# A change to a kernel

A Trainium2 kernel in Tile. Each change is traced through the code before it is run; then its result is given, and at the end why.

## The inputs

The reference program's inputs, by name, type and shape:

~~~text
x: float32 [4, 32, 32, 16]
L0_conv_M: float32 [32, 32, 1, 32, 32, 1]
L0_conv_Wp: float32 [32, 32, 1, 32, 32, 1]
L0_conv_G: float32 [32, 32, 3, 3, 16, 16]
L1_conv_M: float32 [32, 32, 1, 32, 32, 1]
L1_conv_Wp: float32 [32, 32, 1, 32, 32, 1]
L1_conv_G: float32 [32, 32, 3, 3, 16, 16]
L2_conv_M: float32 [32, 32, 1, 32, 32, 1]
L2_conv_Wp: float32 [32, 32, 1, 32, 32, 1]
L2_conv_G: float32 [32, 32, 3, 3, 16, 16]
L3_conv_h0: float32 [16, 16, 1, 1]
L3_conv_numerators: float32 [4, 16, 16, 8, 8]
L3_conv_denumerator: float32 [16, 16, 8, 8]
~~~

## The kernel

This version passes the check below.

~~~python
from contextlib import ExitStack
import concourse.bass as bass
import concourse.tile as tile
from concourse import mybir
from concourse._compat import with_exitstack
F32 = mybir.dt.float32
F32R = mybir.dt.float32r
AF = mybir.ActivationFunctionType
ALU = mybir.AluOpType
AX = mybir.AxisListType
PSUM = bass.MemoryType.PSUM
DRAM = bass.MemoryType.DRAM
P = 128
B, C, S = 4, 16, 32
NBLK = 128
ROW = B * 34
SPAN = 31 * ROW + 3 * 34 + 32
GC = 8
NF = S * (S // 2 + 1)
FCH = [(f, min(P, NF - f)) for f in range(0, NF, P)]
PITCH = 40
HLEN = 8 + S * PITCH
TQ = 4
@with_exitstack
def conv_stack_kernel(ctx, tc, x, M, W, G, den, num, h0, cst, dft, idft, out):
    nc = tc.nc
    const = ctx.enter_context(tc.tile_pool(name="const", bufs=1))
    xp = ctx.enter_context(tc.tile_pool(name="xp", bufs=2))
    work = ctx.enter_context(tc.tile_pool(name="work", bufs=1))
    small = ctx.enter_context(tc.tile_pool(name="small", bufs=2))
    pp = ctx.enter_context(tc.tile_pool(name="patch", bufs=1))
    wp = ctx.enter_context(tc.tile_pool(name="wp", bufs=4))
    gp = ctx.enter_context(tc.tile_pool(name="gp", bufs=1))
    gs = ctx.enter_context(tc.tile_pool(name="gs", bufs=2))
    mp = ctx.enter_context(tc.tile_pool(name="mp", bufs=3))
    junkp = ctx.enter_context(tc.tile_pool(name="junk", bufs=1))
    dram = ctx.enter_context(tc.tile_pool(name="dram", bufs=1, space=DRAM))
    ps = ctx.enter_context(tc.tile_pool(name="ps", bufs=4, space=PSUM))
    def pair_psum():
        return ps.tile([P, 2, 512], F32, tag="pt", name="pt")
    def small_psum():
        return pair_psum()[:, 0, :]
    xs = xp.tile([P, B, NBLK], F32, tag="x", name="x")
    nc.sync.dma_start(out=xs, in_=x)
    cs = const.tile([P, 2, P], F32, name="cs")
    nc.scalar.dma_start(out=cs, in_=cst)
    ident, avg = cs[:, 0, :], cs[:, 1, :]
    ypad = const.tile([P, 3, 4, B, 34], F32, name="ypad")
    nc.gpsimd.memset(ypad, 0.0)
    zrow = const.tile([C, 3 * ROW], F32, name="zrow")
    nc.gpsimd.memset(zrow, 0.0)
    img = dram.tile([C, 3, 34, ROW], F32, name="img")
    for r in (0, 33):
        nc.scalar.dma_start(out=img[:, :, r, :], in_=zrow.rearrange("c (h x) -> c h x", h=3))
    hd = dram.tile([C, C, HLEN], F32, name="hd")
    def group_norm(xt):
        s = small.tile([P, B], F32, tag="s", name="s")
        nc.vector.tensor_reduce(s, xt, AX.X, ALU.add)
        pm = small_psum()
        nc.tensor.matmul(pm[:, :B], lhsT=avg, rhs=s, start=True, stop=True)
        mean = small.tile([P, B], F32, tag="mean", name="mean")
        nc.vector.tensor_copy(mean, pm[:, :B])
        xc = work.tile([P, B, NBLK], F32, tag="xc", name="xc")
        nc.vector.tensor_tensor(
            xc, xt, mean.unsqueeze(2).to_broadcast([P, B, NBLK]), ALU.subtract
        )
        sq = work.tile([P, B, NBLK], F32, tag="sq", name="sq")
        nc.vector.tensor_tensor(sq, xc, xc, ALU.mult)
        ss = small.tile([P, B], F32, tag="ss", name="ss")
        nc.vector.tensor_reduce(ss, sq, AX.X, ALU.add)
        pv = small_psum()
        nc.tensor.matmul(pv[:, :B], lhsT=avg, rhs=ss, start=True, stop=True)
        v = small.tile([P, B], F32, tag="v", name="v")
        nc.vector.tensor_scalar(v, pv[:, :B], 1e-5, None, ALU.add)
        r = small.tile([P, B], F32, tag="r", name="r")
        nc.scalar.activation(r, v, AF.Sqrt)
        ri = small.tile([P, B], F32, tag="ri", name="ri")
        nc.vector.reciprocal(ri, r)
        nc.vector.tensor_tensor(ri, ri, v, ALU.mult)
        nc.vector.tensor_tensor(r, r, ri, ALU.add)
        nc.vector.tensor_scalar(r, r, 0.5, None, ALU.mult)
        rstd = small.tile([P, B], F32, tag="rstd", name="rstd")
        nc.vector.reciprocal(rstd, r)
        y = work.tile([P, B, NBLK], F32, tag="y", name="y")
        nc.vector.tensor_tensor(
            y, xc, rstd.unsqueeze(2).to_broadcast([P, B, NBLK]), ALU.mult
        )
        return y
    def load_patches(y):
        yv = y.rearrange("p b (cc q) -> p cc b q", q=S)
        whole, hi, lo = (ypad[:, k, :, :, 1:33] for k in range(3))
        nc.vector.tensor_copy(whole, yv)
        nc.vector.tensor_copy(hi.bitcast(F32R), yv)
        nc.vector.tensor_tensor(lo, yv, hi, ALU.subtract)
        rows = img[:, :, 1:33, :].rearrange("c h (cc p) x -> p c h cc x", p=8)
        for p in range(8):
            (nc.sync, nc.scalar)[p % 2].dma_start(
                out=rows[p],
                in_=ypad[p * C : (p + 1) * C].rearrange("c h cc b x -> c h cc (b x)"),
            )
        flat = img.rearrange("c h r x -> c h (r x)")
        main = pp.tile([P, 34, B, 34], F32, tag="main", name="main")
        last = pp.tile([P, 34, B, 34], F32R, tag="last", name="last")
        jobs = [(main, 0, t * C, (t // 3) * ROW + t % 3) for t in range(8)]
        jobs += [(last.bitcast(F32), 1 + k % 2, k * C, 2 * ROW + 2) for k in range(8)]
        for n, (to, h, at, shift) in enumerate(jobs):
            (nc.sync, nc.scalar)[n % 2].dma_start(
                out=to[at : at + C].rearrange("c r b x -> c (r b x)")[:, :SPAN],
                in_=flat[:, h, shift : shift + SPAN],
            )
        return main, last
    def load_m(layer, part):
        mt = mp.tile([P, 8, P], F32, tag="mt", name="mt")
        nc.gpsimd.dma_start(out=mt, in_=M[layer][:, part])
        return mt
    def first_term(layer, xt, y):
        py = small_psum()
        for b in range(B):
            nc.tensor.transpose(py[:, bass.ts(b, P)], y[:, b, :], ident)
        yt = work.tile([P, 8, B, C], F32, tag="yt", name="yt")
        nc.vector.tensor_copy(yt, py.rearrange("k (b p c) -> k p b c", b=B, p=8))
        pf = small_psum()
        for pn in range(8):
            mt = load_m(layer, pn)
            for pm in range(8):
                nc.tensor.matmul(
                    pf[:, bass.ts(pn, B * C)],
                    lhsT=mt[:, pm, :],
                    rhs=yt[:, pm].rearrange("k b c -> k (b c)"),
                    start=(pm == 0),
                    stop=(pm == 7),
                )
        ft = work.tile([P, B, 8, C], F32, tag="ft", name="ft")
        nc.vector.tensor_copy(ft, pf.rearrange("k (p b c) -> k b p c", p=8, b=B))
        pb = small_psum()
        for b in range(B):
            nc.tensor.transpose(
                pb[:, bass.ts(b, P)], ft[:, b].rearrange("k p c -> k (p c)"), ident
            )
        xf = work.tile([P, B, NBLK], F32, tag="xf", name="xf")
        nc.vector.tensor_tensor(
            xf, xt, pb.rearrange("p (b n) -> p b n", b=B), ALU.add
        )
        return xf
    def load_g(layer, ch):
        g = gs.tile([P, GC, P], F32, tag="g", name="g")
        g9 = gp.tile([P, GC, P], F32, tag="g9", name="g9")
        cols = bass.ts(ch, GC * P)
        nc.scalar.dma_start(out=g.rearrange("r n m -> r (n m)"), in_=G[layer][:P, cols])
        for t in range(8):
            nc.scalar.dma_start(
                out=g9[t * C : (t + 1) * C].rearrange("r n m -> r (n m)"),
                in_=G[layer][P : P + C, cols],
            )
        mid = g[64 : 64 + C].rearrange("r n (p f) -> r (n p) f", f=C)
        nc.gpsimd.tensor_tensor(
            mid,
            mid,
            ident[64 : 64 + C, 64 : 64 + C].unsqueeze(1).to_broadcast([C, GC * 8, C]),
            ALU.subtract,
        )
        gn = gs.tile([P, GC, P], F32R, tag="gn", name="gn")
        nc.scalar.copy(gn, g9)
        for r in (32, 96):
            lo = gn[r : r + 32]
            nc.vector.tensor_tensor(lo, g9[r : r + 32], lo.bitcast(F32), ALU.subtract)
        return g, gn
    gt = {}
    def next_g(layer, ch):
        layer, ch = layer + ch // (NBLK // GC), ch % (NBLK // GC)
        if layer < 3 and (layer, ch) not in gt:
            gt[layer, ch] = load_g(layer, ch)
    def load_w(layer, blk):
        cc, q = divmod(blk, S)
        wt = wp.tile([P, 2, S * S], F32, tag="w", name="w")
        src = W[layer][cc, :, q : q + 2, :].rearrange("p k m -> p (k m)")
        nc.sync.dma_start(
            out=wt.rearrange("p k m -> p (k m)"),
            in_=src.unsqueeze(1).to_broadcast([8, C, 2 * S * S]),
        )
        return wt
    def conv_layer(layer, xt, side=()):
        y = group_norm(xt)
        main, last = load_patches(y)
        xf = first_term(layer, xt, y)
        for _ in side:
            pass
        acc = work.tile([P, B, NBLK], F32, tag="acc", name="acc")
        jobs = [(blk, a) for blk in range(NBLK) for a in range(2)]
        wt = {}
        def main_taps(job, tiles, start):
            blk, a = job
            for t in range(4):
                nc.tensor.matmul(
                    tiles[t // 2][:, t % 2, :],
                    lhsT=gt[layer, blk // GC][0][:, blk % GC, :],
                    rhs=main[:, bass.ts(t % 2, 16), 2 * a + t // 2, :S],
                    start=start,
                    stop=not start,
                )
        def last_tap(job, tiles, start):
            blk, a = job
            for t in range(4):
                rows = slice(64 * (t % 2), 64 * (t % 2) + 64)
                nc.tensor.matmul(
                    tiles[t // 2][:, t % 2, :],
                    lhsT=gt[layer, blk // GC][1][rows, blk % GC, :],
                    rhs=last[rows, bass.ts(t % 2, 16), 2 * a + t // 2, :S],
                    start=start,
                    stop=not start,
                )
        def second_term(job, tiles):
            blk, a = job
            for t in range(2):
                junk = junkp.tile([P, S * S], F32, tag="junk", name="junk")
                nc.vector.scalar_tensor_tensor(
                    junk,
                    tiles[t].rearrange("p h m -> p (h m)"),
                    0.0,
                    wt[blk // 2][:, blk % 2, :],
                    ALU.min,
                    ALU.mult,
                    accum_out=acc[:, 2 * a + t, blk : blk + 1],
                )
        for one, two in zip(jobs[::2], jobs[1::2]):
            for blk, _ in (one, two):
                if blk % GC == 2:
                    next_g(layer, blk // GC + 1)
                if blk // 2 not in wt:
                    wt[blk // 2] = load_w(layer, blk // 2 * 2)
            p1 = [pair_psum() for _ in range(2)]
            main_taps(one, p1, True)
            p2 = [pair_psum() for _ in range(2)]
            last_tap(one, p1, False)
            last_tap(two, p2, True)
            main_taps(two, p2, False)
            second_term(one, p1)
            second_term(two, p2)
        xn = xp.tile([P, B, NBLK], F32, tag="x", name="x")
        nc.vector.tensor_tensor(xn, xf, acc, ALU.add)
        return xn
    def impulse_response():
        with tc.tile_pool(name="fs", bufs=1) as fs, tc.tile_pool(name="ft", bufs=1) as ft:
            table = fs.tile([65, 2, NF], F32, name="table")
            nc.sync.dma_start(out=table, in_=dft)
            a = fs.tile([65, 2 * P], F32, name="a")
            nc.sync.dma_start(out=a[:64], in_=den)
            nc.gpsimd.memset(a[64:65], 1.0)
            bn = fs.tile([64, 2 * P], F32, name="bn")
            nc.sync.dma_start(out=bn, in_=num)
            h0s = fs.tile([P, 2], F32, name="h0s")
            nc.sync.dma_start(out=h0s, in_=h0)
            hs = fs.tile([P, 2, HLEN], F32, name="hs")
            nc.gpsimd.memset(hs, 0.0)
            H = fs.tile([P, len(FCH), 2, 2 * P], F32, name="H")
            yield
            for ch, (f0, nf) in enumerate(FCH):
                pa, pb = small_psum(), small_psum()
                for ri in range(2):
                    cols = bass.ts(ri, 2 * P)
                    lhs = table[:, ri, f0 : f0 + nf]
                    nc.tensor.matmul(pa[:nf, cols], lhsT=lhs, rhs=a, start=True, stop=True)
                    nc.tensor.matmul(
                        pb[:nf, cols], lhsT=lhs[:64], rhs=bn, start=True, stop=True
                    )
                sa = ft.tile([P, 2, 2 * P], F32, tag="sa", name="sa")
                sb = ft.tile([P, 2, 2 * P], F32, tag="sb", name="sb")
                nc.scalar.copy(sa[:nf], pa[:nf].rearrange("p (r n) -> p r n", r=2))
                nc.scalar.copy(sb[:nf], pb[:nf].rearrange("p (r n) -> p r n", r=2))
                yield
                ar, ai, br, bi = sa[:nf, 0], sa[:nf, 1], sb[:nf, 0], sb[:nf, 1]
                hr, hi = H[:nf, ch, 0], H[:nf, ch, 1]
                d = ft.tile([P, 2 * P], F32, tag="d", name="d")[:nf]
                t = ft.tile([P, 2 * P], F32, tag="t", name="t")[:nf]
                mul = lambda o, u, w: nc.gpsimd.tensor_tensor(o, u, w, ALU.mult)
                mul(d, ar, ar)
                mul(t, ai, ai)
                nc.gpsimd.tensor_tensor(d, d, t, ALU.add)
                nc.vector.reciprocal(d, d)
                mul(hr, br, ar)
                mul(t, bi, ai)
                nc.gpsimd.tensor_tensor(hr, hr, t, ALU.add)
                mul(hr, hr, d)
                mul(hi, bi, ar)
                mul(t, br, ai)
                nc.gpsimd.tensor_tensor(hi, hi, t, ALU.subtract)
                mul(hi, hi, d)
                yield
            for half in range(2):
                ph = [small_psum(), small_psum()]
                for ch, (f0, nf) in enumerate(FCH):
                    for ri in range(2):
                        tb = ft.tile([P, 512], F32, tag="tb", name="tb", bufs=4)
                        nc.sync.dma_start(
                            out=tb[:nf], in_=idft[ri, f0 : f0 + nf, bass.ts(half, 512)]
                        )
                        for ij in range(2):
                            nc.tensor.matmul(
                                ph[ij],
                                lhsT=H[:nf, ch, ri, bass.ts(ij, P)],
                                rhs=tb[:nf],
                                start=(ch == 0 and ri == 0),
                                stop=(ch == len(FCH) - 1 and ri == 1),
                            )
                    yield
                for ij in range(2):
                    to = hs[:, ij, 8:].rearrange("p (q r) -> p q r", r=PITCH)
                    nc.scalar.copy(
                        to[:, bass.ts(half, 16), :S],
                        ph[ij].rearrange("p (q r) -> p q r", r=S),
                    )
                yield
            at = hs[:, :, 8]
            nc.vector.tensor_tensor(at, at, h0s, ALU.add)
            hv = hd.rearrange("(h j) i t -> h (j i) t", h=2)
            for ij in range(2):
                nc.sync.dma_start(out=hv[ij], in_=hs[:, ij, :])
            yield
    def load_toeplitz(k):
        t = tp.tile([P, C, TQ * PITCH], F32, tag="t", name="t")
        hv = hd.rearrange("j i t -> i j t")
        for p in range(8):
            at = 8 + k * TQ * PITCH - p
            (nc.sync, nc.scalar)[p % 2].dma_start(
                out=t[p * C : (p + 1) * C], in_=hv[:, :, at : at + TQ * PITCH]
            )
        return t
    next_g(0, 0)
    xs = conv_layer(0, xs, impulse_response())
    xs = conv_layer(1, xs)
    xs = conv_layer(2, xs)
    y3 = const.tile([P, 4, 31 + S, B], F32, name="y3")
    nc.gpsimd.memset(y3, 0.0)
    y = group_norm(xs)
    nc.vector.tensor_copy(
        y3[:, :, 31:, :], y.rearrange("p b (cc q) -> p cc q b", q=S)
    )
    xr = work.tile([P, 4, S, B], F32, tag="sq", name="xr")
    nc.scalar.copy(xr, xs.rearrange("p b (cc q) -> p cc q b", q=S))
    px = small_psum()
    for cc in range(4):
        nc.tensor.transpose(
            px[:, bass.ts(cc, P)], xr[:, cc].rearrange("p q b -> p (q b)"), ident
        )
    xo = work.tile([P, S, C], F32, tag="xo", name="xo")
    nc.scalar.copy(xo, px.rearrange("n (r j) -> n r j", j=C))
    tp = ctx.enter_context(tc.tile_pool(name="tp", bufs=3))
    po = small_psum()
    pov = po.rearrange("n (j r) -> n j r", j=C)
    for k in range(S // TQ):
        t = load_toeplitz(k)
        for q in range(TQ):
            dq = k * TQ + q
            for cc in range(4):
                nc.tensor.matmul(
                    pov[:, :, 8 * cc :],
                    lhsT=y3[:, cc, 31 - dq : 31 - dq + S, :].rearrange("p q b -> p (q b)"),
                    rhs=t[:, :, q * PITCH : q * PITCH + S - 8 * cc],
                    start=(dq == 0 and cc == 0),
                    stop=(dq == S - 1 and cc == 3),
                )
    nc.vector.tensor_tensor(xo, xo, pov.rearrange("n j r -> n r j"), ALU.add)
    nc.sync.dma_start(out=out, in_=xo)
def _tables():
    import numpy as np
    at = np.arange(P)
    same = (at[:, None] % C) // 2 == (at[None, :] % C) // 2
    cst = np.stack([np.eye(P), same / (16.0 * NBLK)], 1).astype(np.float32)
    kx, ky = (v.ravel() for v in np.meshgrid(np.arange(S // 2 + 1), np.arange(S), indexing="ij"))
    def phase(u, v):
        return 2 * np.pi * ((ky[None] * u[:, None] + kx[None] * v[:, None]) % S) / S
    u, v = (w.ravel() for w in np.meshgrid(np.arange(9), np.arange(9), indexing="ij"))
    inner = (u > 0) & (v > 0)
    ph = phase(u, v)
    dft = np.empty((65, 2, NF))
    for r, f in enumerate((np.cos(ph), -np.sin(ph))):
        dft[:64, r] = f[inner]
        dft[64, r] = f[~inner].sum(0)
    q, p = (w.ravel() for w in np.meshgrid(np.arange(S), np.arange(S), indexing="ij"))
    ph = phase(p, q).T
    w = (np.where((kx == 0) | (kx == S // 2), 1.0, 2.0) / (S * S))[:, None]
    idft = np.stack([w * np.cos(ph), -w * np.sin(ph)])
    return cst, dft.astype(np.float32), idft.astype(np.float32)
def kernel(**inputs):
    import numpy as np
    import concourse.bacc as bacc
    from concourse.bass_utils import run_bass_kernel_spmd
    cst, dft, idft = _tables()
    arrays = {
        "x": np.asarray(inputs["x"]).reshape(B, 4, 8, S, C).transpose(2, 4, 0, 1, 3).reshape(P, B, NBLK)
    }
    for i in range(3):
        m = np.asarray(inputs[f"L{i}_conv_M"]).reshape(4, 8, S, 4, 8, S)
        g = np.asarray(inputs[f"L{i}_conv_G"]).reshape(4, 8, S, 9, C, C)
        arrays[f"M{i}"] = m.transpose(3, 5, 1, 4, 0, 2).reshape(P, 8, 8, P)
        arrays[f"W{i}"] = np.asarray(inputs[f"L{i}_conv_Wp"]).reshape(4, 8, S, S * S)
        arrays[f"G{i}"] = g.transpose(3, 4, 0, 2, 1, 5).reshape(9 * C, NBLK * P)
    d = np.asarray(inputs["L3_conv_denumerator"]).transpose(2, 3, 1, 0)
    n = np.asarray(inputs["L3_conv_numerators"])[0].transpose(2, 3, 1, 0)
    arrays["den"], arrays["num"] = d.reshape(64, 2 * P), n.reshape(64, 2 * P)
    h0 = np.asarray(inputs["L3_conv_h0"]).reshape(C, C).T
    arrays["h0"] = h0.reshape(2, P).T
    arrays.update(cst=cst, dft=dft, idft=idft)
    nc = bacc.Bacc("TRN2", target_bir_lowering=False, num_devices=1)
    arrays = {f"in_{k}_dram": np.ascontiguousarray(v) for k, v in arrays.items()}
    t = {
        k: nc.dram_tensor(k, v.shape, mybir.dt.from_np(v.dtype), kind="ExternalInput").ap()
        for k, v in arrays.items()
    }
    t = {k[3:-5]: v for k, v in t.items()}
    out = nc.dram_tensor("out_0_dram", (P, S, C), F32, kind="ExternalOutput").ap()
    with tile.TileContext(nc) as tc:
        conv_stack_kernel(
            tc, t["x"], *([t[f"{k}{i}"] for i in range(3)] for k in "MWG"),
            t["den"], t["num"], t["h0"], t["cst"], t["dft"], t["idft"], out,
        )
    r = run_bass_kernel_spmd(nc, [arrays], core_ids=[0])
    got = r.results[0]["out_0_dram"].reshape(S, B, S, C)
    return np.ascontiguousarray(got.transpose(1, 2, 0, 3))
~~~

## The check

Each version is built for the chip and then run in the instruction-level simulator with its race detector on. The run must end, and the outputs must be finite and agree with the reference within bounds. A version can fail by a data race, a semaphore race, a deadlock, NaN or inf, wrong values, a read of memory that it has not written, or a refusal by the build. The simulator fills memory that was never written with NaN and refuses most reads of bytes that still belong to an earlier tile. Tile gives a tile its slot at its first write; tiles of one tag take their slots in the order in which the code first writes them, while other ready work may be reordered; a deadlock over slots is found when the kernel is built. The race detector takes semaphore waits and drains, with what follows from them, as order. Queue order serves between TensorE's matmuls and transposes, except in the row-tile case below; on another engine it does not order a compute instruction's write after an earlier compute instruction's read, whatever the distance. It also counts as data races, when nothing orders them, two engines on one PSUM bank and 32-partition quadrant, reads included; two matmuls from different row tiles of one tiling mode into one bank and quadrant; and two Pool instructions in which different Q7 cores both read or both write the same 16 partitions, the cores being counted from each operand's start partition. A wait on an engine's compute instruction covers its earlier compute instructions. Most reads of SBUF or PSUM bytes last written under another tensor's name are refused, padding included.

## Change 1, to the kernel above

~~~diff
--- before.py
+++ after.py
@@ -14,7 +14,7 @@
 B, C, S = 4, 16, 32
 NBLK = 128
 ROW = B * 34
-SPAN = 31 * ROW + 3 * 34 + 32
+SPAN = 15 * ROW + 3 * 34 + 32
 GC = 8
 NF = S * (S // 2 + 1)
 FCH = [(f, min(P, NF - f)) for f in range(0, NF, P)]
@@ -42,9 +42,9 @@
         return pair_psum()[:, 0, :]
     xs = xp.tile([P, B, NBLK], F32, tag="x", name="x")
     nc.sync.dma_start(out=xs, in_=x)
-    cs = const.tile([P, 2, P], F32, name="cs")
+    cs = const.tile([P, 2 * P + C], F32, name="cs")
     nc.scalar.dma_start(out=cs, in_=cst)
-    ident, avg = cs[:, 0, :], cs[:, 1, :]
+    ident, avg, mid = cs[:, :P], cs[:, P : 2 * P], cs[:, 2 * P :]
     ypad = const.tile([P, 3, 4, B, 34], F32, name="ypad")
     nc.gpsimd.memset(ypad, 0.0)
     zrow = const.tile([C, 3 * ROW], F32, name="zrow")
@@ -99,16 +99,21 @@
                 in_=ypad[p * C : (p + 1) * C].rearrange("c h cc b x -> c h cc (b x)"),
             )
         flat = img.rearrange("c h r x -> c h (r x)")
-        main = pp.tile([P, 34, B, 34], F32, tag="main", name="main")
-        last = pp.tile([P, 34, B, 34], F32R, tag="last", name="last")
-        jobs = [(main, 0, t * C, (t // 3) * ROW + t % 3) for t in range(8)]
-        jobs += [(last.bitcast(F32), 1 + k % 2, k * C, 2 * ROW + 2) for k in range(8)]
-        for n, (to, h, at, shift) in enumerate(jobs):
-            (nc.sync, nc.scalar)[n % 2].dma_start(
-                out=to[at : at + C].rearrange("c r b x -> c (r b x)")[:, :SPAN],
-                in_=flat[:, h, shift : shift + SPAN],
-            )
-        return main, last
+        ims = [
+            pp.tile([P, 16, B, 34], d, tag=f"im{k}", name=f"im{k}")
+            for k, d in enumerate((F32, F32, F32R))
+        ]
+        jobs = [(t // 4, 0, t % 4, t) for t in range(8)] + [(2, 1 + k % 2, k, 8) for k in range(4)]
+        n = 0
+        for half in range(2):
+            for im, h, at, tap in jobs:
+                at, shift = 64 * half + C * at, (16 * half + tap // 3) * ROW + tap % 3
+                (nc.sync, nc.scalar)[n % 2].dma_start(
+                    out=ims[im][at : at + C].bitcast(F32).rearrange("c r b x -> c (r b x)")[:, :SPAN],
+                    in_=flat[:, h, shift : shift + SPAN],
+                )
+                n += 1
+        return ims
     def load_m(layer, part):
         mt = mp.tile([P, 8, P], F32, tag="mt", name="mt")
         nc.gpsimd.dma_start(out=mt, in_=M[layer][:, part])
@@ -143,28 +148,28 @@
         )
         return xf
     def load_g(layer, ch):
-        g = gs.tile([P, GC, P], F32, tag="g", name="g")
+        ga = gs.tile([P, GC, P], F32, tag="ga", name="ga")
+        gb = gs.tile([P, GC, P], F32, tag="gb", name="gb")
         g9 = gp.tile([P, GC, P], F32, tag="g9", name="g9")
-        cols = bass.ts(ch, GC * P)
-        nc.scalar.dma_start(out=g.rearrange("r n m -> r (n m)"), in_=G[layer][:P, cols])
-        for t in range(8):
+        src = G[layer][:, bass.ts(ch, GC * P)]
+        for half in range(2):
+            rows = slice(64 * half, 64 * half + 64)
+            nc.scalar.dma_start(out=ga[rows].rearrange("r n m -> r (n m)"), in_=src[:64])
+            nc.scalar.dma_start(out=gb[rows].rearrange("r n m -> r (n m)"), in_=src[64:P])
+        for k in range(8):
             nc.scalar.dma_start(
-                out=g9[t * C : (t + 1) * C].rearrange("r n m -> r (n m)"),
-                in_=G[layer][P : P + C, cols],
+                out=g9[k * C : (k + 1) * C].rearrange("r n m -> r (n m)"), in_=src[P : P + C]
             )
-        mid = g[64 : 64 + C].rearrange("r n (p f) -> r (n p) f", f=C)
+        gv = gb.rearrange("r n (p f) -> r (n p) f", f=C)
         nc.gpsimd.tensor_tensor(
-            mid,
-            mid,
-            ident[64 : 64 + C, 64 : 64 + C].unsqueeze(1).to_broadcast([C, GC * 8, C]),
-            ALU.subtract,
+            gv, gv, mid.unsqueeze(1).to_broadcast([P, GC * 8, C]), ALU.subtract
         )
         gn = gs.tile([P, GC, P], F32R, tag="gn", name="gn")
         nc.scalar.copy(gn, g9)
         for r in (32, 96):
             lo = gn[r : r + 32]
             nc.vector.tensor_tensor(lo, g9[r : r + 32], lo.bitcast(F32), ALU.subtract)
-        return g, gn
+        return ga, gb, gn
     gt = {}
     def next_g(layer, ch):
         layer, ch = layer + ch // (NBLK // GC), ch % (NBLK // GC)
@@ -181,61 +186,38 @@
         return wt
     def conv_layer(layer, xt, side=()):
         y = group_norm(xt)
-        main, last = load_patches(y)
+        ims = load_patches(y)
         xf = first_term(layer, xt, y)
         for _ in side:
             pass
         acc = work.tile([P, B, NBLK], F32, tag="acc", name="acc")
-        jobs = [(blk, a) for blk in range(NBLK) for a in range(2)]
-        wt = {}
-        def main_taps(job, tiles, start):
-            blk, a = job
-            for t in range(4):
-                nc.tensor.matmul(
-                    tiles[t // 2][:, t % 2, :],
-                    lhsT=gt[layer, blk // GC][0][:, blk % GC, :],
-                    rhs=main[:, bass.ts(t % 2, 16), 2 * a + t // 2, :S],
-                    start=start,
-                    stop=not start,
-                )
-        def last_tap(job, tiles, start):
-            blk, a = job
-            for t in range(4):
-                rows = slice(64 * (t % 2), 64 * (t % 2) + 64)
-                nc.tensor.matmul(
-                    tiles[t // 2][:, t % 2, :],
-                    lhsT=gt[layer, blk // GC][1][rows, blk % GC, :],
-                    rhs=last[rows, bass.ts(t % 2, 16), 2 * a + t // 2, :S],
-                    start=start,
-                    stop=not start,
-                )
-        def second_term(job, tiles):
-            blk, a = job
-            for t in range(2):
+        for blk in range(NBLK):
+            if blk % GC == 2:
+                next_g(layer, blk // GC + 1)
+            if blk % 2 == 0:
+                wt = load_w(layer, blk)
+            for b in range(B):
+                pt = pair_psum()
+                for k, (w, im) in enumerate(zip(gt[layer, blk // GC], ims)):
+                    for half in range(2):
+                        rows = slice(64 * half, 64 * half + 64)
+                        nc.tensor.matmul(
+                            pt[:, half, :],
+                            lhsT=w[rows, blk % GC, :],
+                            rhs=im[rows, :, b, :S],
+                            start=k == 0,
+                            stop=k == 2,
+                        )
                 junk = junkp.tile([P, S * S], F32, tag="junk", name="junk")
                 nc.vector.scalar_tensor_tensor(
                     junk,
-                    tiles[t].rearrange("p h m -> p (h m)"),
+                    pt.rearrange("p h m -> p (h m)"),
                     0.0,
-                    wt[blk // 2][:, blk % 2, :],
+                    wt[:, blk % 2, :],
                     ALU.min,
                     ALU.mult,
-                    accum_out=acc[:, 2 * a + t, blk : blk + 1],
+                    accum_out=acc[:, b, blk : blk + 1],
                 )
-        for one, two in zip(jobs[::2], jobs[1::2]):
-            for blk, _ in (one, two):
-                if blk % GC == 2:
-                    next_g(layer, blk // GC + 1)
-                if blk // 2 not in wt:
-                    wt[blk // 2] = load_w(layer, blk // 2 * 2)
-            p1 = [pair_psum() for _ in range(2)]
-            main_taps(one, p1, True)
-            p2 = [pair_psum() for _ in range(2)]
-            last_tap(one, p1, False)
-            last_tap(two, p2, True)
-            main_taps(two, p2, False)
-            second_term(one, p1)
-            second_term(two, p2)
         xn = xp.tile([P, B, NBLK], F32, tag="x", name="x")
         nc.vector.tensor_tensor(xn, xf, acc, ALU.add)
         return xn
@@ -365,7 +347,8 @@
     import numpy as np
     at = np.arange(P)
     same = (at[:, None] % C) // 2 == (at[None, :] % C) // 2
-    cst = np.stack([np.eye(P), same / (16.0 * NBLK)], 1).astype(np.float32)
+    mid = (at % 64 < C)[:, None] * np.eye(C)[at % C]
+    cst = np.concatenate([np.eye(P), same / (16.0 * NBLK), mid], 1).astype(np.float32)
     kx, ky = (v.ravel() for v in np.meshgrid(np.arange(S // 2 + 1), np.arange(S), indexing="ij"))
     def phase(u, v):
         return 2 * np.pi * ((ky[None] * u[:, None] + kx[None] * v[:, None]) % S) / S
~~~

### Trace

1. Hunks in order.
- `SPAN` goes from 31 rows to 15 rows plus the tail.
- `cs` becomes `[P, 2 * P + C]` and gains the view `mid`. `ident` and `avg` become flat slices.
- `load_patches`: `main` and `last` are replaced by three tiles `im0`, `im1`, `im2` in pool `pp`, filled by 24 DMAs.
- `load_g`: `g` becomes `ga` and `gb` (two bufs each), both duplicated in partitions 0-63 and 64-127. The Pool subtract spans 128 partitions.
- `conv_layer`: one pair tile per (blk, b), six K=64 matmuls, one vector instruction. `wt` is a plain variable.
- `_tables`: `cst` is concatenated to 272 columns.

2. Patch extents. ROW = 136, so SPAN = 2040 + 102 + 32 = 2174. A partition of `im` holds 16·136 = 2176 elements. The largest element read by `im[rows, :, b, :S]` is 15·136 + 3·34 + 31 = 2173, inside the written 0..2173. The two elements left unwritten are never read. On the source side the largest shift is half 1, tap 8: (16+2)·136 + 2 = 2450, and 2450 + 2174 = 4624 = 34·136, exactly the end of `flat`. No overrun.

3. Are all partitions filled? For `im0`, taps 0..3 land at 0,16,32,48 and again at 64..112. `im1` takes taps 4..7 likewise. `im2` takes k = 0..3 in each half, h = 1,2,1,2. That is 24 DMAs of 16 partitions, 3·128 partitions in all. The source rows of `img` are all written: rows 0 and 33 from `zrow`, rows 1..32 from `ypad`, whose columns 0 and 33 remain from the memset. Half 0, tap 0 starts at row 0; half 1, tap 4 starts at row 17, column shift 1, which is the centre of output row 16. The geometry agrees.

4. Do the weights meet the same taps? `src[:64]` holds taps 0..3 times C rows, and `src[64:P]` taps 4..7. Both are stored in both halves, so `ga[rows]` pairs with `im0[rows]` and `gb[rows]` with `im1[rows]`. For tap 8, `gn` is rounded everywhere and replaced by the remainder at 32..63 and 96..127. In each half this gives (hi x, hi w), (lo x, hi w), (hi x, lo w), (lo x, lo w), the full product expansion, once.

5. The centre correction. Tap 4 now sits at `gb` partitions 0..15 and 64..79. Host `mid = (at % 64 < C)[:, None] * np.eye(C)[at % C]` is nonzero at exactly p 0..15 and 64..79: p=0 gives column 0, p=79 gives column 15, p=16 gives zeros. `gv` is [128, 64, 16] and the broadcast is `[P, GC * 8, C]` = [128, 64, 16]. Subtracting zero elsewhere changes nothing. `mid` is written by the `cs` DMA (272 columns both sides) before any read. The name is bound in the outer function, and `load_g` no longer assigns it, so there is no unbound local.

6. Pool cores. The old subtract started at partition 64; the new one starts at 0 with all operands spanning 128, so core k handles its own 16k block for input and output. `gb`'s other writers are DMAs. In place, element for element, no other core touches the bytes. Both operands are in SBUF, legal for Pool.

7. Is any PSUM bank written from two row tiles? `pt` is [P, 2, 512] fp32, two banks, four slots covering eight banks. `lhsT=w[rows, ...]` at start partition 0 writes `pt[:, 0, :]`, the even bank; start 64 writes `pt[:, 1, :]`, the odd bank. First trip blk 0, b 0: slot banks 2i and 2i+1, k = 0,1,2, each k once per half. The fifth tile returns to the same slot, with the same bank parity. The Trainium skill's PSUM page states that different row tiles of one tiling mode in one bank and quadrant collide; here each row tile owns its parity. Small tiles use only the even bank: K=128, 65, 64 or 32, all from partition 0. Hence no row tile at 64 reaches an even bank at all.

8. Accumulation bits. `start=k == 0` clears one bank, and only one group is open per bank. `k == 2` closes it. Both groups of a pair interleave, but in separate banks, so neither clears the other. Mixing fp32 and fp32r passes in one bank is fp32 accumulation either way.

9. Reader order. The vector instruction reads both banks of `pt`. It needs both final matmuls, from different row tiles. The TensorE page says matmuls complete in program order, even across tiles, and the check counts a wait as covering earlier instructions; Tile tracks both dependencies. Reuse four tiles later needs that read done before half 0 writes; half 1 of the same tile also depends on that read. Closed by Tile's generated wait on slot release.

10. Output order. `rhs` flattens to 16·32 = 512 columns; column half·512 + r·32 + m equals image row 16·half + r. `wt[:, blk % 2, :]` uses the same index. At blk 0 and 1 one load serves both; blk 2 loads again; blk 127 uses the load at 126, index 1. `accum_out` covers b 0..3 for each blk, 512 columns in total, so `acc` is complete before the add.

11. Slots and deadlock. Chunk 1 is loaded at blk 2 into the second slot of `ga`, `gb`, `gn`; chunk 2 at blk 10 reuses chunk 0's slots, last read at blk 7. At blk 122 chunk 16 becomes layer+1, chunk 0; layer 3 is excluded. `g9` has one buffer, released by the copy and two subtracts of its own chunk. The `im` tags have one buffer each; the next layer's fill waits on reads of the finished layer, and nothing in that layer needs the new fill.

12. Space. `pp` goes from 2·18496 = 36992 to 3·8704 = 26112 bytes, `gs` grows by 8192, `cs` by 64. The net is a drop of 2624 bytes.

13. Operand legality. Would fp32 with 64 rows starting at partition 64 be refused? Start partitions 0 and 64 are allowed row positions on the TensorE page, and nothing there restricts fp32. The moving size is 512, one bank. `ims[im][at : at + C].bitcast(F32)` has the source's dtype, F32, so the DMA does not cast.

14. Weighing. No fault has followed from the printed lines. The riskiest new access is the paired K=64 matmuls from two row tiles in flight together; `pt[:, half, :]` closes it by giving each row tile its own bank. A smaller doubt remains in the builder's treatment of fp32 at row 64. The forecast is that the version passes.

Verdict before the run: it passes the check (chance of passing: 89 in 100).

### Result

The version passed the check. It also gave the right result on a Trainium2 chip.

## Why change 1 passed

A near version failed with a data race:

~~~text
PsumBankConflict: PSUM bank conflict (core 0): PE WRITE(pt_505) and the earlier PE WRITE(pt_505) both use PSUM bank 5, partitions 0-31, and nothing orders them: the earlier instruction is PE instruction #136 and engine PE is only synchronized with PE instructions through #126. PSUM collision: two Tensor Engine matmuls from different row tiles (stationary operands at SBUF partitions 64 and 0, tiling mode 64x128) write the same PSUM bank quadrant (partitions 0-127 and 0-127) without ordering. The PE array runs different row tiles of one tiling mode concurrently; on trn2 this is NRT error 1004 (PSUM_COLLISION) at 4 or more fp32 columns per matmul and silently wrong sums at 1-2 columns.
[cut]
~~~

From that version to this one (the hunks that bear on the fault; 4 others are left out):

~~~diff
--- before.py
+++ after.py
@@ -101,14 +100,19 @@
             )
         flat = img.rearrange("c h r x -> c h (r x)")
-        main = pp.tile([P, 34, B, 34], F32, tag="main", name="main")
-        last = pp.tile([P, 34, B, 34], F32R, tag="last", name="last")
-        jobs = [(main, 0, t * C, (t // 3) * ROW + t % 3) for t in range(8)]
-        jobs += [(last.bitcast(F32), 1 + k % 2, k * C, 2 * ROW + 2) for k in range(8)]
-        for n, (to, h, at, shift) in enumerate(jobs):
-            (nc.sync, nc.scalar)[n % 2].dma_start(
-                out=to[at : at + C].rearrange("c r b x -> c (r b x)")[:, :SPAN],
-                in_=flat[:, h, shift : shift + SPAN],
-            )
-        return main, last
+        ims = [
+            pp.tile([P, 16, B, 34], d, tag=f"im{k}", name=f"im{k}")
+            for k, d in enumerate((F32, F32, F32R))
+        ]
+        jobs = [(t // 4, 0, t % 4, t) for t in range(8)] + [(2, 1 + k % 2, k, 8) for k in range(4)]
+        n = 0
+        for half in range(2):
+            for im, h, at, tap in jobs:
+                at, shift = 64 * half + C * at, (16 * half + tap // 3) * ROW + tap % 3
+                (nc.sync, nc.scalar)[n % 2].dma_start(
+                    out=ims[im][at : at + C].bitcast(F32).rearrange("c r b x -> c (r b x)")[:, :SPAN],
+                    in_=flat[:, h, shift : shift + SPAN],
+                )
+                n += 1
+        return ims
     def load_m(layer, part):
         mt = mp.tile([P, 8, P], F32, tag="mt", name="mt")
@@ -145,19 +149,19 @@
         return xf
     def load_g(layer, ch):
-        g = gs.tile([P, GC, P], F32, tag="g", name="g")
+        ga = gs.tile([P, GC, P], F32, tag="ga", name="ga")
+        gb = gs.tile([P, GC, P], F32, tag="gb", name="gb")
         g9 = gp.tile([P, GC, P], F32, tag="g9", name="g9")
-        cols = bass.ts(ch, GC * P)
-        nc.scalar.dma_start(out=g.rearrange("r n m -> r (n m)"), in_=G[layer][:P, cols])
-        for t in range(8):
+        src = G[layer][:, bass.ts(ch, GC * P)]
+        for half in range(2):
+            rows = slice(64 * half, 64 * half + 64)
+            nc.scalar.dma_start(out=ga[rows].rearrange("r n m -> r (n m)"), in_=src[:64])
+            nc.scalar.dma_start(out=gb[rows].rearrange("r n m -> r (n m)"), in_=src[64:P])
+        for k in range(8):
             nc.scalar.dma_start(
-                out=g9[t * C : (t + 1) * C].rearrange("r n m -> r (n m)"),
-                in_=G[layer][P : P + C, cols],
+                out=g9[k * C : (k + 1) * C].rearrange("r n m -> r (n m)"), in_=src[P : P + C]
             )
-        mid = g[64 : 64 + C].rearrange("r n (p f) -> r (n p) f", f=C)
+        gv = gb.rearrange("r n (p f) -> r (n p) f", f=C)
         nc.gpsimd.tensor_tensor(
-            mid,
-            mid,
-            ident[64 : 64 + C, 64 : 64 + C].unsqueeze(1).to_broadcast([C, GC * 8, C]),
-            ALU.subtract,
+            gv, gv, mid.unsqueeze(1).to_broadcast([P, GC * 8, C]), ALU.subtract
         )
         gn = gs.tile([P, GC, P], F32R, tag="gn", name="gn")
@@ -183,11 +187,9 @@
     def conv_layer(layer, xt, side=()):
         y = group_norm(xt)
-        main, last = load_patches(y)
+        ims = load_patches(y)
         xf = first_term(layer, xt, y)
         for _ in side:
             pass
         acc = work.tile([P, B, NBLK], F32, tag="acc", name="acc")
-        halves = [(0, 0), (1, 1), (0, 2), (1, 3), (0, 1), (1, 0), (0, 3), (1, 2)]
-        ninth = [(0, 1), (1, 0), (0, 3), (1, 2)]
         for blk in range(NBLK):
             if blk % GC == 2:
@@ -195,33 +197,26 @@
             if blk % 2 == 0:
                 wt = load_w(layer, blk)
-            g, gn = (w[:, blk % GC, :] for w in gt[layer, blk // GC])
-            for a in range(2):
-                pt = [pair_psum() for _ in range(2)]
-                first = {}
-                for n, (r, t) in enumerate(halves + ninth):
-                    rows = slice(64 * r, 64 * r + 64)
-                    w, im = (g, main) if n < 8 else (gn, last)
-                    mm = nc.tensor.matmul(
-                        pt[t // 2][:, t % 2, :],
-                        lhsT=w[rows],
-                        rhs=im[rows, bass.ts(t % 2, 16), 2 * a + t // 2, :S],
-                        start=n < 4,
-                        stop=n >= 8,
-                    )
-                    if n < 4:
-                        first[t] = mm
-                    elif n < 8:
-                        tc.add_manual_dep(mm.ins, first[t].ins.name, SYNC, reason="row tiles")
-                for t in range(2):
-                    junk = junkp.tile([P, S * S], F32, tag="junk", name="junk")
-                    nc.vector.scalar_tensor_tensor(
-                        junk,
-                        pt[t].rearrange("p h m -> p (h m)"),
-                        0.0,
-                        wt[:, blk % 2, :],
-                        ALU.min,
-                        ALU.mult,
-                        accum_out=acc[:, 2 * a + t, blk : blk + 1],
-                    )
+            for b in range(B):
+                pt = pair_psum()
+                for k, (w, im) in enumerate(zip(gt[layer, blk // GC], ims)):
+                    for half in range(2):
+                        rows = slice(64 * half, 64 * half + 64)
+                        nc.tensor.matmul(
+                            pt[:, half, :],
+                            lhsT=w[rows, blk % GC, :],
+                            rhs=im[rows, :, b, :S],
+                            start=k == 0,
+                            stop=k == 2,
+                        )
+                junk = junkp.tile([P, S * S], F32, tag="junk", name="junk")
+                nc.vector.scalar_tensor_tensor(
+                    junk,
+                    pt.rearrange("p h m -> p (h m)"),
+                    0.0,
+                    wt[:, blk % 2, :],
+                    ALU.min,
+                    ALU.mult,
+                    accum_out=acc[:, b, blk : blk + 1],
+                )
         xn = xp.tile([P, B, NBLK], F32, tag="x", name="x")
         nc.vector.tensor_tensor(xn, xf, acc, ALU.add)
~~~

The change could most easily have broken in PSUM. Two K=64 row tiles, at SBUF partitions 0 and 64, now run through every output. `rows = slice(64 * half, 64 * half + 64)` and `pt[:, half, :]` use the same `half`, so each 512-column fp32 output fills one bank and each bank takes all three terms from one row tile. This works because the DMAs in `load_patches` and `load_g` place all taps in both partition halves.

The near version wrote `pt[t // 2][:, t % 2, :]` with `rows` from `r`. For t=1, `halves` holds both (1, 1) and (0, 1), so one bank took row tile 64 and row tile 0. Only `tc.add_manual_dep(..., SYNC, ...)` was meant to separate them. The message reports PE writes to `pt_505` in bank 5 from tiles at 64 and 0, with PE synchronized only through #126 while the earlier write is #136. The exact pair is not named; likely it is an n < 4 write and a later write of the same `t`. Why the manual dependency gave no covering wait is not printed.

The deciding rule is in both the message and the PSUM skill page: different row tiles of one tiling mode must not write one bank and quadrant unordered. The chip run of the passing version gave the right result; no chip run of the near version is shown.

The trace in hindsight. Step 7 decided it: it tied each row tile to one bank parity and also checked the small tiles, whose matmuls all start at partition 0 and use the even bank. The recounts hold: 2450 + 2174 = 4624 = 34·136; 24 DMAs of 16 partitions; 36992 down to 26112 bytes, plus 8192 and 64, a net drop of 2624. Step 14 kept a doubt whether the builder accepts fp32 at row 64; the build and the chip run settle that for these shapes. Step 9 leaned on Tile's generated waits, which are not printed; the pass supports it in the simulator.

To carry over. When a matmul is split into row tiles at different SBUF start partitions, list for every PSUM bank and quadrant which row tiles write it, including earlier users of the slot; a bank fed by one row tile needs no order between tiles, while a manual dependency between two must be shown to yield a wait.
